# Separate per-engine event orders for VectorE and ScalarE in the attention phase

A Trainium2 kernel in raw Bass, reviewed for correctness before it was run.

## The reference

~~~python
import numpy as np
import jax
import jax.numpy as jnp
def _softmax(x, axis=-1):
    return jax.nn.softmax(x, axis=axis)
def _gelu(x):
    return jax.nn.gelu(x, approximate=True)
def _silu(x):
    return jax.nn.silu(x)
def _sigmoid(x):
    return jax.nn.sigmoid(x)
def _layernorm(x, axis=-1, eps=1e-05):
    m = jnp.mean(x, axis=axis, keepdims=True)
    v = jnp.var(x, axis=axis, keepdims=True)
    return (x - m) / jnp.sqrt(v + eps)
def _scatter_add(tgt, idx, src, axis=0):
    return tgt.at[idx].add(src)
def _segment_sum(src, seg, n):
    return jax.ops.segment_sum(src, seg, n)
kernel_name = 'mk_xattn_ffn_d1_seqx_r4_8020da'
def setup_inputs(seed: int=0):
    np.random.seed(seed)
    _w = jnp.asarray
    def _rec_inputs():
        import jax
        import jax.numpy as jnp
        _rk = jax.random.key(seed)
        x = -0.0002928 + 1 * jax.random.normal(jax.random.fold_in(_rk, 1), (2, 1024, 256), jnp.float32)
        _lenS = 1024 - jax.random.randint(jax.random.fold_in(_rk, 7), (2,), 0, max(1, 1024 // 4) + 1, jnp.int32)
        _lenS2 = 154 - jax.random.randint(jax.random.fold_in(_rk, 8), (2,), 0, max(1, 154 // 4) + 1, jnp.int32)
        _ctx_1024P = jax.random.normal(jax.random.fold_in(_rk, 11), (2, 16, 256), jnp.float32)
        _ctx_1024c = jax.random.dirichlet(jax.random.fold_in(_rk, 511), 0.3 * jnp.ones((16,), jnp.float32), (2, 154))
        _ctx_1024t = jnp.einsum('bsk,bkd->bsd', _ctx_1024c, _ctx_1024P)
        _ctx_1024t = _ctx_1024t * jax.lax.rsqrt(jnp.mean(jnp.square(_ctx_1024t)) + 1e-12) * 0.953939
        ctx_1024 = -1.39393e-06 + 0.999914 * (_ctx_1024t + 0.3 * jax.random.normal(jax.random.fold_in(_rk, 611), (2, 154, 256), jnp.float32))
        _validS = jnp.arange(1024)[None, :] < _lenS[:, None]
        _validS2 = jnp.arange(154)[None, :] < _lenS2[:, None]
        _causal = jnp.tril(jnp.ones((1024, 1024), dtype=bool))
        mask_1x1xSxS2_bk1 = jnp.broadcast_to(_validS2[0:1, None, None, :], (1, 1, 1024, 154))
        return (x, ctx_1024, mask_1x1xSxS2_bk1)
    x, ctx_1024, mask_1x1xSxS2_bk1 = _rec_inputs()
    def _L0_xattn_setup():
        import jax, jax.numpy as jnp
        import numpy as np
        import math
        B, S, D_EMB = (2, 512, 256)
        H, D_HEAD, D_OUT = (16, 64, 256)
        D_MID = H * D_HEAD
        NEG = jnp.float32(-1e+30)
        key = jax.random.key(seed)
        ks = jax.random.split(key, 11)
        sc = 0.02
        inp = {'x_q': jax.random.normal(ks[0], (B, S, D_EMB), jnp.float32), 'x_k': jax.random.normal(ks[1], (B, S, D_EMB), jnp.float32), 'x_v': jax.random.normal(ks[2], (B, S, D_EMB), jnp.float32), 'mask_mat': jnp.triu(jnp.ones((S, S), jnp.bool_), k=1)[None, None], 'Wq': jax.random.normal(ks[3], (D_EMB, D_MID), jnp.float32) * sc, 'bq': jnp.zeros((D_MID,), jnp.float32), 'Wk': jax.random.normal(ks[4], (D_EMB, D_MID), jnp.float32) * sc, 'bk': jnp.zeros((D_MID,), jnp.float32), 'Wv': jax.random.normal(ks[5], (D_EMB, D_MID), jnp.float32) * sc, 'bv': jnp.zeros((D_MID,), jnp.float32), 'Wo': jax.random.normal(ks[6], (D_MID, D_OUT), jnp.float32) * sc, 'bo': jnp.zeros((D_OUT,), jnp.float32)}
        return inp
    _L0_xattn_all = _L0_xattn_setup()
    _L0_xattn_in = {k: v for k, v in _L0_xattn_all.items() if k in ('Wq', 'bq', 'Wk', 'bk', 'Wv', 'bv', 'Wo', 'bo')}
    del _L0_xattn_all
    def _L0_ffn_setup():
        import jax, jax.numpy as jnp
        import numpy as np
        B, N, D = (4, 1024, 256)
        E, S, F = (16, 64, 512)
        DO = 256
        EPS = 1e-05
        def _layernorm(x, g, b):
            mu = jnp.mean(x, axis=-1, keepdims=True)
            var = jnp.mean(jnp.square(x - mu), axis=-1, keepdims=True)
            return (x - mu) * jax.lax.rsqrt(var + EPS) * g + b
        key = jax.random.key(seed)
        ks = jax.random.split(key, 8)
        d = {'x': jax.random.normal(ks[0], (B, N, D), dtype=jnp.float32), 'norm_g': jnp.ones((D,), jnp.float32), 'norm_b': jnp.zeros((D,), jnp.float32), 'slot_g': jnp.ones((D,), jnp.float32), 'slot_b': jnp.zeros((D,), jnp.float32), 'scale': jnp.ones((1,), jnp.float32), 'slot_embeds': jax.random.normal(ks[1], (E, S, D), jnp.float32) / np.sqrt(D), 'Wg': jax.random.normal(ks[2], (E, D, F), jnp.float32) * np.sqrt(2.0 / (D + F)), 'bg': jnp.zeros((E, F), jnp.float32), 'Wu': jax.random.normal(ks[3], (E, D, F), jnp.float32) * np.sqrt(2.0 / (D + F)), 'bu': jnp.zeros((E, F), jnp.float32), 'Wd': jax.random.normal(ks[4], (E, F, DO), jnp.float32) * np.sqrt(2.0 / (F + DO)), 'bd': jnp.zeros((E, DO), jnp.float32)}
        return d
    _L0_ffn_all = _L0_ffn_setup()
    _L0_ffn_in = {k: v for k, v in _L0_ffn_all.items() if k in ('norm_g', 'norm_b', 'slot_g', 'slot_b', 'scale', 'slot_embeds', 'Wg', 'bg', 'Wu', 'bu', 'Wd', 'bd')}
    del _L0_ffn_all
    return {'x': x, 'ctx_1024': ctx_1024, 'mask_1x1xSxS2_bk1': mask_1x1xSxS2_bk1, 'L0_xattn_Wq': _L0_xattn_in['Wq'], 'L0_xattn_bq': _L0_xattn_in['bq'], 'L0_xattn_Wk': _L0_xattn_in['Wk'], 'L0_xattn_bk': _L0_xattn_in['bk'], 'L0_xattn_Wv': _L0_xattn_in['Wv'], 'L0_xattn_bv': _L0_xattn_in['bv'], 'L0_xattn_Wo': _L0_xattn_in['Wo'], 'L0_xattn_bo': _L0_xattn_in['bo'], 'L0_ffn_norm_g': _L0_ffn_in['norm_g'], 'L0_ffn_norm_b': _L0_ffn_in['norm_b'], 'L0_ffn_slot_g': _L0_ffn_in['slot_g'], 'L0_ffn_slot_b': _L0_ffn_in['slot_b'], 'L0_ffn_scale': _L0_ffn_in['scale'], 'L0_ffn_slot_embeds': _L0_ffn_in['slot_embeds'], 'L0_ffn_Wg': _L0_ffn_in['Wg'], 'L0_ffn_bg': _L0_ffn_in['bg'], 'L0_ffn_Wu': _L0_ffn_in['Wu'], 'L0_ffn_bu': _L0_ffn_in['bu'], 'L0_ffn_Wd': _L0_ffn_in['Wd'], 'L0_ffn_bd': _L0_ffn_in['bd']}
def reference(x, ctx_1024, mask_1x1xSxS2_bk1, L0_xattn_Wq, L0_xattn_bq, L0_xattn_Wk, L0_xattn_bk, L0_xattn_Wv, L0_xattn_bv, L0_xattn_Wo, L0_xattn_bo, L0_ffn_norm_g, L0_ffn_norm_b, L0_ffn_slot_g, L0_ffn_slot_b, L0_ffn_scale, L0_ffn_slot_embeds, L0_ffn_Wg, L0_ffn_bg, L0_ffn_Wu, L0_ffn_bu, L0_ffn_Wd, L0_ffn_bd):
    import jax
    import jax.numpy as jnp
    def _L0_xattn_ref(x_q, x_k, x_v, mask_mat, Wq, bq, Wk, bk, Wv, bv, Wo, bo):
        import jax, jax.numpy as jnp
        import numpy as np
        import math
        B, S, D_EMB = (2, 512, 256)
        H, D_HEAD, D_OUT = (16, 64, 256)
        D_MID = H * D_HEAD
        NEG = jnp.float32(-1e+30)
        b, sq, _ = x_q.shape
        sk = x_k.shape[1]
        q = (x_q @ Wq + bq).reshape(b, sq, H, D_HEAD).transpose(0, 2, 1, 3)
        k = (x_k @ Wk + bk).reshape(b, sk, H, D_HEAD).transpose(0, 2, 1, 3)
        v = (x_v @ Wv + bv).reshape(b, sk, H, D_HEAD).transpose(0, 2, 1, 3)
        s0 = jnp.einsum('bhqd,bhkd->bhqk', q, k) / math.sqrt(D_HEAD)
        s0 = jnp.where(mask_mat, NEG, s0)
        p = jax.nn.softmax(s0, axis=-1)
        s1 = jnp.einsum('bhqk,bhkd->bhqd', p, v)
        s1 = s1.transpose(0, 2, 1, 3).reshape(b, sq, D_MID)
        return s1 @ Wo + bo
    def _L0_ffn_ref(x, norm_g, norm_b, slot_g, slot_b, scale, slot_embeds, Wg, bg, Wu, bu, Wd, bd):
        import jax, jax.numpy as jnp
        import numpy as np
        B, N, D = (4, 1024, 256)
        E, S, F = (16, 64, 512)
        DO = 256
        EPS = 1e-05
        def _layernorm(x, g, b):
            mu = jnp.mean(x, axis=-1, keepdims=True)
            var = jnp.mean(jnp.square(x - mu), axis=-1, keepdims=True)
            return (x - mu) * jax.lax.rsqrt(var + EPS) * g + b
        x = _layernorm(x, norm_g, norm_b)
        se = _layernorm(slot_embeds, slot_g, slot_b) * scale
        logits = jnp.einsum('bnd,esd->bnes', x, se)
        dispatch = jax.nn.softmax(logits, axis=1)
        combine = jax.nn.softmax(logits.reshape(x.shape[0], x.shape[1], -1), axis=-1)
        slots = jnp.einsum('bnd,bnes->besd', x, dispatch)
        gate = jax.nn.gelu(jnp.einsum('besd,edf->besf', slots, Wg) + bg[None, :, None, :], approximate=False)
        up = jnp.einsum('besd,edf->besf', slots, Wu) + bu[None, :, None, :]
        eout = jnp.einsum('besf,efo->beso', gate * up, Wd) + bd[None, :, None, :]
        eout = eout.reshape(eout.shape[0], -1, eout.shape[-1])
        return jnp.einsum('bns,bso->bno', combine, eout)
    x = x + _L0_xattn_ref(_layernorm(x, axis=-1), ctx_1024, ctx_1024, mask_1x1xSxS2_bk1, L0_xattn_Wq, L0_xattn_bq, L0_xattn_Wk, L0_xattn_bk, L0_xattn_Wv, L0_xattn_bv, L0_xattn_Wo, L0_xattn_bo)
    x = x + _L0_ffn_ref(_layernorm(x, axis=-1), L0_ffn_norm_g, L0_ffn_norm_b, L0_ffn_slot_g, L0_ffn_slot_b, L0_ffn_scale, L0_ffn_slot_embeds, L0_ffn_Wg, L0_ffn_bg, L0_ffn_Wu, L0_ffn_bu, L0_ffn_Wd, L0_ffn_bd)
    return x
_drawn_inputs = setup_inputs
def setup_inputs(seed=0):
    import zlib
    import numpy as np
    out = dict(_drawn_inputs(seed))
    spreads = {'L0_xattn_bq': (0.0, 0.8),
     'L0_xattn_bk': (0.0, 0.8),
     'L0_xattn_bv': (0.0, 0.1),
     'L0_xattn_bo': (0.0, 0.1),
     'L0_ffn_norm_g': (1.0, 0.2),
     'L0_ffn_norm_b': (0.0, 0.1),
     'L0_ffn_slot_g': (1.0, 0.2),
     'L0_ffn_slot_b': (0.0, 0.1),
     'L0_ffn_bg': (0.0, 0.1),
     'L0_ffn_bu': (0.0, 0.1),
     'L0_ffn_bd': (0.0, 0.1)}
    factors = {'L0_xattn_Wq': 6.072, 'L0_xattn_Wk': 5.753}
    for name, (base, spread) in spreads.items():
        noise = np.random.default_rng([zlib.crc32(name.encode()), seed]).standard_normal(out[name].shape)
        drawn = base * np.exp(spread * noise) if base else spread * noise
        out[name] = jnp.asarray(drawn.astype(out[name].dtype))
    for name, factor in factors.items():
        out[name] = (out[name] * factor).astype(out[name].dtype)
    return out
~~~

## The kernel before

This version passed the check below.

Parts that the change does not touch are left out, as marked.

~~~python
from contextlib import ExitStack
import concourse.bass as bass
from concourse import mybir
P = 128
F32 = mybir.dt.float32
F32R = mybir.dt.float32r
BF16 = mybir.dt.bfloat16
U8 = mybir.dt.uint8
ALU = mybir.AluOpType
ACT = mybir.ActivationFunctionType
AX = mybir.AxisListType.X
EPS = 1e-5
MASKED = -1e30
PASSES = ((0, 0), (0, 1), (1, 0))
def attention_schedule(groups, quads):
    steps = groups * quads
    order = [("LN", 0), ("XN", 0), ("xT", 0, 0), ("xT", 0, 1), ("Q", 0, 0), ("Q", 0, 1)]
    for n in range(steps + 2):
        g, q = divmod(n, quads)
        now, nxt, last, before = n < steps, n + 1 < steps, 1 <= n <= steps, n >= 2
        order += [("Q", n + 1, 0)] * nxt
        order += [("R", n - 1, 1)] * last
        order += [("S", n, 0, 0)] * now
        order += [("PV", n - 2, 0)] * before
        order += [("S", n, 0, 1)] * now
        order += [("T", n - 1, 0)] * last
        order += [("Q", n + 1, 1)] * nxt
        order += [("R", n, 0)] * now
        order += [("S", n, 1, 0)] * now
        order += [("T", n - 1, 1)] * last
        if q == 1 and g + 1 < groups:
            order += [("LN", g + 1)]
        order += [("PV", n - 2, 1)] * before
        order += [("S", n, 1, 1)] * now
        order += [("T", n - 1, 2)] * last
        if q == 1 and g >= 1:
            order += [("Y", g - 1, 0), ("Y", g - 1, 1)]
        if q == 1 and g + 1 < groups:
            order += [("XN", g + 1)]
        if q == quads - 2 and g + 1 < groups and now:
            order += [("xT", g + 1, 0), ("xT", g + 1, 1)]
    return order
def program(nc, io):
    x, ctx, mask = io["x"], io["ctx_1024"], io["mask_1x1xSxS2_bk1"]
    Wq, bq, Wk, bk = (io["L0_xattn_" + n] for n in ("Wq", "bq", "Wk", "bk"))
    Wv, bv, Wo, bo = (io["L0_xattn_" + n] for n in ("Wv", "bv", "Wo", "bo"))
    norm_g, norm_b, slot_g, slot_b = (io["L0_ffn_" + n] for n in ("norm_g", "norm_b", "slot_g", "slot_b"))
    scale, slot_embeds = io["L0_ffn_scale"], io["L0_ffn_slot_embeds"]
    Wg, bg, Wu, bu, Wd, bd = (io["L0_ffn_" + n] for n in ("Wg", "bg", "Wu", "bu", "Wd", "bd"))
    out, logits_dram = io["out"], io["logits"]
    B, N, D = x.shape
    SK = ctx.shape[1]
    DM = Wq.shape[1]
    DH = 64
    E, SLOTS, _ = slot_embeds.shape
    F = Wg.shape[2]
    KD = D // P
    TILES = B * N // P
    TB = N // P
    GROUPS = TILES // 2
    PAIRS = DM // P
    QUADS = PAIRS // 2
    TAIL = SK - P
    PK = 2 * SK
    T4 = 4 * TAIL
    ES = E * SLOTS
    ST = ES // P
    FT = F // P
    DN = D + 2
    assert D == 2 * P and DM == 1024 and ES == 1024 and F == 512 and B == 2 and T4 <= P
    prologue = [("cT", k) for k in range(KD)] + [("K", p) for p in range(PAIRS)] \
        + [("V", b, c, t) for b in range(B) for c in range(2) for t in range(2)]
    attention = attention_schedule(GROUPS, QUADS)
    logits = [("seT", t) for t in range(ST)] + [("N2", 0), ("N2", 1), ("N2", 2), ("x2T", 0)]
    for i in range(TILES):
        logits += [("x2T", i + 1)] * (i + 1 < TILES) + [("N2", i + 3)] * (i + 3 < TILES) + [("L", i)]
    slots = [("CM", b) for b in range(B)] + [("E", 0), ("E", 1), ("D", 0)]
    for n in range(B * ST):
        slots += [("E", n + 2)] * (n + 2 < B * ST) + [("D", n + 1)] * (n + 1 < B * ST) + [("sT", n)]
    experts = [("GU", 0)]
    for e in range(E):
        experts += [("GU", e + 1)] * (e + 1 < E) + [("HT", e), ("EO", e)]
    pieces = [(e, w) for e in range(2) for w in range(3)]
    for kind, e in experts:
        if e + 2 < E and kind == "GU":
            pieces += [(e + 2, 0), (e + 2, 1)]
        elif e + 2 < E and kind == "EO":
            pieces += [(e + 2, 2)]
    piece_no = {piece: i for i, piece in enumerate(pieces)}
    combine = [("C", 0), ("CT", 0, 0), ("CT", 0, 1)]
    for i in range(TILES):
        combine += [("C", i + 1), ("CT", i + 1, 0), ("CT", i + 1, 1)] * (i + 1 < TILES) + [("CO", i)]
    acc_no, t_no, s_no, high_no = {}, {}, {}, {}
    for ev in prologue + attention + logits + slots + experts + combine:
        if ev[0] in ("cT", "K", "V", "xT", "Q", "PV", "Y", "seT", "x2T", "D", "sT", "HT", "EO", "CO"):
            acc_no[ev] = len(acc_no)
        if ev[0] == "T":
            t_no[ev] = len(t_no)
        if ev[0] == "S":
            s_no[ev] = len(s_no)
        if ev[0] in ("cT", "xT", "Q", "PV", "seT", "x2T", "sT", "HT", "EO"):
            high_no[ev] = len(high_no)
    top = ExitStack()
    top.enter_context(nc.allow_non_contiguous_dma(reason="three bias vectors, one value a partition"))
    def sb(stack, name, shape, dt=F32):
        return stack.enter_context(nc.sbuf_tensor(name, shape, dt))
    def halves(stack, name, shape):
        return [sb(stack, name + "_high", shape, F32R), sb(stack, name + "_low", shape, F32R)]
    def sem(name):
        return top.enter_context(nc.semaphore(name))
    ident = sb(top, "ident", [P, P])
    ident16 = sb(top, "ident16", [P, P], BF16)
    ones = sb(top, "ones", [P, P])
    x1 = sb(top, "x1", [P, TILES, D])
    gain = sb(top, "gain", [P, D])
    shift = sb(top, "shift", [P, D])
    eps = sb(top, "eps", [P, 2])
    mhalf = sb(top, "mhalf", [P, ST])
    mv2 = sb(top, "mv2", [P, TILES, 2])
    rstd2 = sb(top, "rstd2", [P, TILES])
    neg_amax = sb(top, "neg_amax", [P, TILES])
    csum = sb(top, "csum", [P, TILES])
    crec = sb(top, "crec", [P, TILES])
    att = ExitStack()
    bo_b = sb(att, "bo_b", [P, D])
    bq_c = sb(att, "bq_c", [P, PAIRS])
    bk_c = sb(att, "bk_c", [P, PAIRS])
    bv_c = sb(att, "bv_c", [P, PAIRS])
    maskb = sb(att, "maskb", [P, TB, SK], BF16)
    wkq = halves(att, "wkq", [P, KD, DM])
    wvo = halves(att, "wvo", [P, 2 * DM])
    wv = [w[:, :].rearrange("p (k n) -> p k n", k=KD) for w in wvo]
    wo = [w[:, :].rearrange("p (k n) -> p k n", k=PAIRS) for w in wvo]
    kbd = halves(att, "kbd", [P, B, PAIRS, PK])
    vm = halves(att, "vm", [P, B, PAIRS, 3 * DH])
    vt = halves(att, "vt", [T4, B, QUADS, 4 * DH])
    xn = sb(att, "xn", [P, 2, D])
    bst = sb(att, "bst", [P, 2, 6])
    bmv = sb(att, "bmv", [P, 2, 2])
    rstd = sb(att, "rstd", [P, 2, 2])
    bst2 = sb(att, "bst2", [P, 6])
    norm2 = sb(att, "norm2", [P, 6, 2])
    nmax = sb(att, "nmax", [P, 2, 2])
    psums = sb(att, "psums", [P, 2, 2, 2])
    prec = sb(att, "prec", [P, 2, 2, 2])
    xT = halves(att, "xT", [P, KD, 2 * P])
    pro = ExitStack()
    wraw = sb(pro, "wraw", [P, 2, 2 * DM])
# ... lines 149 to 198 left out
    RAW = 6
# ... lines 200 to 202 left out
    BW = 2 * F + D
# ... lines 204 to 216 left out
    ps = top.enter_context(nc.psum_tensor("ps", [P, 8, 512], F32))
    def acc(no):
        return ps[:, 4 + no % 4, :]
    d_ctx, d_bk, d_x, d_small, d_mask, d_gain, d_se = (sem(s) for s in (
        "d_ctx", "d_bk", "d_x", "d_small", "d_mask", "d_gain", "d_se"))
# ... lines 222 to 250 left out
    ATT_END = acc_no[("Y", GROUPS - 1, 1)] + 1
    SLOTS_END = acc_no[("sT", B * ST - 1)] + 1
    EXPERTS_END = acc_no[("EO", E - 1)] + 1
    def wait_used(eng, ev):
        eng.wait_ge(acc_free, acc_no[ev] + 1)
    def wait_done(eng, ev):
        eng.wait_ge(acc_full, acc_no[ev] + 1)
    def weight_piece(e, w):
        return [(w_gu[s][:, e % 2, w] if w < 2 else w_d[s][:, e % 2]) for s in range(2)]
    block = top.enter_context(nc.Block())
    @block.sync
    def _(sp):
        sp.dma_start(ctx_main[:], ctx[:, 0:P].rearrange("b p d -> p b d")).then_inc(d_ctx, 16)
        sp.dma_start(ctx_tail[:], ctx[:, P:SK].rearrange("b p d -> p b d")).then_inc(d_ctx, 16)
        weights = [w.rearrange("(k p) n -> p k n", p=P) for w in (Wk, Wv, Wq, Wo)]
        def load_weights(i):
            if i >= 2:
                sp.wait_ge(split_high, i - 1)
# ... lines 269 to 295 left out
        sp.wait_ge(d_lst, 16 * TILES)
        for bias, at in ((bg, 0), (bu, F), (bd, 2 * F)):
            sp.dma_start(b_raw[:, at:at + bias.shape[1]], bias).then_inc(d_bias, 16)
        for i, (e, w) in enumerate(pieces):
            if i >= RAW:
                sp.wait_ge(w_high, i - RAW + 1)
# ... lines 302 to 320 left out
    @block.gpsimd
    def _(pool):
        steps = [0]
        def link(ins):
            steps[0] += 1
            ins.then_inc(pool_step, 1)
# ... lines 327 to 337 left out
        pool.wait_ge(d_small, 48)
        for ev in attention:
            if ev[0] == "LN":
                g = ev[1]
# ... lines 342 to 372 left out
        pool.wait_ge(acc_free, ATT_END)
        pool.wait_ge(d_gain, 32)
        pool.wait_ge(se_var, 1)
        link(pool.tensor_tensor(srs[:, 0], smv[:, :, 1], eps[:, 0:1].to_broadcast([P, ST]), ALU.add))
        pool.tensor_tensor(srs[:, 1], srs[:, 0], mhalf[:], ALU.pow).then_inc(se_rstd, 1)
        for ev in logits:
            if ev[0] == "N2":
                i = ev[1]
                pool.wait_ge(x2_centered, i + 1)
                link(pool.tensor_tensor(x2f[:, i % 3], x2f[:, i % 3], gain[:], ALU.mult))
                pool.tensor_tensor(x2f[:, i % 3], x2f[:, i % 3], shift[:], ALU.add).then_inc(x2_ready, 1)
            elif ev[0] == "x2T":
                i = ev[1]
                pool.wait_ge(x2_high, i + 1)
                pool.tensor_tensor(x2[1][:, i, 0:D], x2f[:, i % 3], x2[0][:, i, 0:D], ALU.subtract).then_inc(x2_low, 1)
        for ev in slots:
            if ev[0] == "E":
                n = ev[1]
                b, t = divmod(n, ST)
                pool.wait_ge(cm_ready, B)
                if n >= 2:
                    pool.wait_ge(d_low, n - 1)
                pool.tensor_tensor(disp_f[:, n % 2], lsb[:, b * TB:(b + 1) * TB, t * P:(t + 1) * P],
                                   nb_b[:, b, t * P:(t + 1) * P].unsqueeze(1).to_broadcast([P, TB, P]), ALU.add)\
                    .then_inc(d_shift, 1)
        pool.wait_ge(acc_free, SLOTS_END)
        for e in range(E):
            i = piece_no[e, 2]
            pool.wait_ge(w_high, i + 1)
            high, low = weight_piece(e, 2)
            pool.tensor_tensor(low, w_raw[:, i % RAW].rearrange("p (k n) -> p k n", k=FT), high, ALU.subtract)\
                .then_inc(down_low, 1)
    @block.scalar
    def _(act):
        def high_half(ev, dst, src, bias=0.0):
            wait_done(act, ev)
            act.activation(dst, src, ACT.Identity, bias=bias).then_inc(acc_high, 1)
        def split_weights(i, dst):
            act.wait_ge(d_w[i], 16)
            act.copy(dst, wraw[:, i % 2]).then_inc(split_high, 1)
        split_weights(0, wkq[0][:].rearrange("p k n -> p (k n)"))
        act.wait_ge(d_bk, 16)
        for ev in prologue:
            no = acc_no[ev]
            if ev[0] == "cT":
                high_half(ev, cT[0][:, ev[1]], acc(no)[:, 0:B * SK].rearrange("p (b s) -> p b s", b=B))
                if ev[1] == KD - 1:
                    split_weights(1, wvo[0][:])
            elif ev[0] == "K":
                p = ev[1]
                act.wait_ge(k_ready, p + 1)
                act.copy(kbd[0][0:DH, :, p, 0:SK], k_f[0:DH, p % 2])
                act.copy(kbd[0][DH:P, :, p, SK:PK], k_f[DH:P, p % 2]).then_inc(k_high, 1)
            else:
                _, b, c, t = ev
                if t == 0:
                    wait_done(act, ev)
                    act.copy(vm[0][:, b, 4 * c:4 * c + 4, :].rearrange("p q (a d) -> p q a d", a=3)[:, :, 0:3:2],
                             acc(no).rearrange("p (q a d) -> p q a d", q=4, a=2)).then_inc(v_high, 1)
                else:
                    act.wait_ge(v_ready, b * 2 + c + 1)
                    act.copy(vt[0][:, b, 2 * c:2 * c + 2, :], v_f[:]).then_inc(v_high, 1)
        wait_done(act, ("K", PAIRS - 1))
        split_weights(2, wkq[0][:].rearrange("p k n -> p (k n)"))
        wait_done(act, prologue[-1])
        split_weights(3, wvo[0][:])
        act.wait_ge(split_low, 4)
        act.wait_ge(v_low, 2 * B)
        act.wait_ge(mask_ready, 1)
        act.wait_ge(d_small, 48)
        for ev in attention:
            no = acc_no.get(ev)
            if ev[0] == "xT":
                high_half(ev, xT[0][:, ev[2]], acc(no)[:, 0:2 * P])
            elif ev[0] == "Q":
                _, n, pp = ev
                p = 2 * (n % QUADS) + pp
                high_half(ev, qT[0][:, n % 2, pp], acc(no)[:, 0:2 * P], bq_c[:, p:p + 1])
            elif ev[0] == "S":
                _, n, pp, j = ev
                s = s_no[ev]
                act.wait_ge(s_max, s + 1)
                if n >= 1:
                    act.wait_ge(norm_ready, 2 * (n - 1) + pp + 1)
                for h in range(2):
                    ins = act.activation(expo[:, pp, j, h, :], ps[:, s % 2, h * SK:(h + 1) * SK], ACT.Exp,
                                         bias=nmax[:, s % 2, h:h + 1],
                                         accum_out=psums[:, pp, j, h:h + 1])
                ins.then_inc(s_exp, 1)
            elif ev[0] == "T":
                _, n, t = ev
                k = t_no[ev]
                act.wait_ge(t_full, k + 1)
                if n >= 2:
                    wait_done(act, ("PV", n - 2, 1))
                rows, tiles = (P, 2) if t < 2 else (T4, 1)
                act.copy(pT[0][0:rows, n % 2, 2 * t:2 * t + tiles],
                         ps[0:rows, 2 + k % 2, 0:tiles * 2 * P].rearrange("p (t n) -> p t n", t=tiles))\
                    .then_inc(t_high, 1)
            elif ev[0] == "PV":
                _, n, pp = ev
                p = 2 * (n % QUADS) + pp
                high_half(ev, oT[0][:, p], acc(no)[:, 0:2 * P], bv_c[:, p:p + 1])
        act.wait_ge(acc_free, ATT_END)
        for ev in logits:
            no = acc_no.get(ev)
            if ev[0] == "seT":
                t = ev[1]
                high_half(ev, seT[0][:, :, t * P:(t + 1) * P], acc(no)[:, 0:2 * P].rearrange("p (k s) -> p k s", k=KD))
            elif ev[0] == "x2T":
                i = ev[1]
                high_half(ev, x2T[0][:, i % 2], acc(no)[:, 0:2 * P].rearrange("p (k s) -> p k s", k=KD))
                act.copy(x2[0][:, i, 0:D], x2f[:, i % 3]).then_inc(x2_high, 1)
            elif ev[0] == "L":
                i = ev[1]
                act.wait_ge(l_full, i + 1)
                act.copy(lsb[:, i].rearrange("p (c n) -> p c n", c=2), ps[:, 2 * (i % 2):2 * (i % 2) + 2, :])\
                    .then_inc(l_ready, 1)
        for ev in slots:
            no = acc_no.get(ev)
            if ev[0] == "CM":
                b = ev[1]
                act.wait_ge(cm_bcast, b + 1)
                act.copy(nb_b[:, b].rearrange("p (c n) -> p c n", c=2), ps[:, 0:2, :]).then_inc(cm_ready, 1)
            elif ev[0] == "E":
                n = ev[1]
                act.wait_ge(d_shift, n + 1)
                act.activation(disp_f[:, n % 2], disp_f[:, n % 2], ACT.Exp).then_inc(d_exp, 1)
                if n >= 3:
                    wait_done(act, ("D", n - 3))
                act.wait_ge(d_exp, n + 1)
                act.copy(disp[0][:, n % 3], disp_f[:, n % 2]).then_inc(d_high, 1)
            elif ev[0] == "sT":
                b, t = divmod(ev[1], ST)
                wait_done(act, ev)
                for k in range(KD):
                    ins = act.copy(sT[0][:, k, 2 * t:2 * t + 2, b, :],
                                   acc(no)[:, k * P:(k + 1) * P].rearrange("p (e s) -> p e s", e=2))
                ins.then_inc(acc_high, 1)
        act.wait_ge(acc_free, SLOTS_END)
        act.wait_ge(d_lst, 16 * TILES)
        def weights_high(e, w):
            i = piece_no[e, w]
            act.wait_ge(d_raw[i % RAW], 16 * (i // RAW + 1))
# ... lines 517 to 525 left out
        for ev in experts:
            no = acc_no.get(ev)
            if ev[0] == "GU":
                e = ev[1]
# ... lines 530 to 566 left out
    def _(dve):
        steps = [0]
        def link(ins):
            steps[0] += 1
            ins.then_inc(dve_step, 1)
            dve.wait_ge(dve_step, steps[0])
        def low_half(ev, dst, src, high, bias=None):
            dve.wait_ge(acc_high, high_no[ev] + 1)
            if bias is None:
                dve.tensor_tensor(dst, src, high, ALU.subtract).then_inc(acc_free, 1)
            else:
                dve.scalar_tensor_tensor(out=dst, in0=src, scalar=bias, in1=high, op0=ALU.add, op1=ALU.subtract)\
                    .then_inc(acc_free, 1)
        dve.memset(eps[:], EPS)
        dve.memset(mhalf[:], -0.5)
        dve.memset(ones[:], 1.0)
        dve.memset(kbd[0][:].bitcast(F32), 0.0)
        dve.memset(kbd[1][:].bitcast(F32), 0.0)
        dve.memset(vm[0][:].bitcast(F32), 0.0)
        dve.memset(vm[1][:].bitcast(F32), 0.0).then_inc(const_dve, 1)
        def split_weights(i, high, low):
            dve.wait_ge(split_high, i + 1)
            dve.tensor_tensor(low, wraw[:, i % 2], high, ALU.subtract).then_inc(split_low, 1)
        flat = [w[:].rearrange("p k n -> p (k n)") for w in wkq]
        split_weights(0, flat[0], flat[1])
        dve.wait_ge(d_bk, 16)
        dve.wait_ge(const_pool, 2)
        for ev in prologue:
            no = acc_no[ev]
            if ev[0] == "cT":
                k = ev[1]
                low_half(ev, cT[1][:, k], acc(no)[:, 0:B * SK].rearrange("p (b s) -> p b s", b=B), cT[0][:, k])
                if k == KD - 1:
                    wait_used(dve, ev)
                    for s in range(2):
                        for kk in range(KD):
                            ins = dve.tensor_copy(cT4[s][:, kk],
                                                  cT[s][:, kk, :, P:SK].unsqueeze(2).to_broadcast([P, B, 4, TAIL]))
                    ins.then_inc(cT4_ready, 1)
                    split_weights(1, wvo[0][:], wvo[1][:])
            elif ev[0] == "K":
                p = ev[1]
                wait_done(dve, ev)
                if p >= 2:
                    dve.wait_ge(k_low, p - 1)
                dve.tensor_scalar(k_f[:, p % 2], acc(no)[:, 0:B * SK].rearrange("p (b s) -> p b s", b=B),
                                  bk_c[:, p:p + 1], DH ** -0.5, ALU.add, ALU.mult).then_inc(k_ready, 1)
                dve.wait_ge(k_high, p + 1)
                dve.tensor_tensor(kbd[1][0:DH, :, p, 0:SK], k_f[0:DH, p % 2], kbd[0][0:DH, :, p, 0:SK], ALU.subtract)\
                    .then_inc(acc_free, 1)
                dve.tensor_tensor(kbd[1][DH:P, :, p, SK:PK], k_f[DH:P, p % 2], kbd[0][DH:P, :, p, SK:PK], ALU.subtract)\
                    .then_inc(k_low, 1)
            else:
                _, b, c, t = ev
                m = 4 * b + 2 * c + t
                if t == 0:
                    src = acc(no).rearrange("p (q a d) -> p q a d", q=4, a=2)
                    view = [v[:, b, 4 * c:4 * c + 4, :].rearrange("p q (a d) -> p q a d", a=3)[:, :, 0:3:2] for v in vm]
                    dve.wait_ge(v_high, m + 1)
                    dve.tensor_tensor(view[1], src, view[0], ALU.subtract).then_inc(acc_free, 1)
                else:
                    wait_done(dve, ev)
                    if m >= 2:
                        dve.wait_ge(v_low, m // 2)
                    dve.tensor_tensor(v_f[:], acc(no)[0:T4, :].rearrange("p (q n) -> p q n", q=2),
                                      quad_mask[:].rearrange("p a d -> p (a d)").unsqueeze(1).to_broadcast([T4, 2, 4 * DH]),
                                      ALU.mult).then_inc(v_ready, 1)
                    dve.wait_ge(v_high, m + 1)
                    dve.tensor_tensor(vt[1][:, b, 2 * c:2 * c + 2, :], v_f[:], vt[0][:, b, 2 * c:2 * c + 2, :],
                                      ALU.subtract).then_inc(v_low, 1)
                    dve.wait_ge(v_low, m // 2 + 1)
                    dve.engine_nop().then_inc(acc_free, 1)
        dve.wait_ge(d_mask, 16)
        dve.tensor_scalar(maskb[:], mask_u8[:], MASKED, None, ALU.mult).then_inc(mask_ready, 1)
        split_weights(2, flat[0], flat[1])
        split_weights(3, wvo[0][:], wvo[1][:])
        dve.wait_ge(split_low, 4)
        dve.wait_ge(mask_ready, 1)
        dve.wait_ge(d_small, 48)
        for ev in attention:
            no = acc_no.get(ev)
            if ev[0] == "LN":
                g = ev[1]
                dve.wait_ge(d_x, 16 if g == 0 else 32)
                for j in range(2):
                    ins = dve.bn_stats(bst[:, j], x1[:, 2 * g + j])
                link(ins)
                for j in range(2):
                    ins = dve.bn_aggr(bmv[:, j], bst[:, j])
                ins.then_inc(var_ready, 1)
            elif ev[0] == "XN":
                g = ev[1]
                dve.wait_ge(rstd_ready, g + 1)
                dve.wait_ge(var_ready, g + 1)
                if g:
                    wait_done(dve, ("xT", g - 1, 1))
                for j in range(2):
                    ins = dve.tensor_scalar(xn[:, j], x1[:, 2 * g + j], bmv[:, j, 0:1], rstd[:, 1, j:j + 1],
                                            ALU.subtract, ALU.mult)
                ins.then_inc(xn_ready, 1)
            elif ev[0] == "xT":
                low_half(ev, xT[1][:, ev[2]], acc(no)[:, 0:2 * P], xT[0][:, ev[2]])
            elif ev[0] == "Q":
                _, n, pp = ev
                p = 2 * (n % QUADS) + pp
                low_half(ev, qT[1][:, n % 2, pp], acc(no)[:, 0:2 * P], qT[0][:, n % 2, pp], bq_c[:, p:p + 1])
            elif ev[0] == "S":
                s = s_no[ev]
                dve.wait_ge(s_full, s + 1)
                dve.tensor_reduce(nmax[:, s % 2], ps[:, s % 2, 0:PK].rearrange("p (h k) -> p h k", h=2), AX, ALU.max,
                                  negate=True).then_inc(s_max, 1)
            elif ev[0] == "R":
                _, n, pp = ev
                dve.wait_ge(s_exp, s_no[("S", n, pp, 1)] + 1)
                if n >= 1:
                    dve.wait_ge(norm_ready, 2 * (n - 1) + pp + 1)
                dve.reciprocal(prec[:, pp], psums[:, pp]).then_inc(recip_ready, 1)
            elif ev[0] == "T":
                _, n, t = ev
                k = t_no[ev]
                dve.wait_ge(t_high, k + 1)
                rows, tiles = (P, 2) if t < 2 else (T4, 1)
                dve.tensor_tensor(pT[1][0:rows, n % 2, 2 * t:2 * t + tiles],
                                  ps[0:rows, 2 + k % 2, 0:tiles * 2 * P].rearrange("p (t n) -> p t n", t=tiles),
                                  pT[0][0:rows, n % 2, 2 * t:2 * t + tiles], ALU.subtract).then_inc(t_free, 1)
            elif ev[0] == "PV":
                _, n, pp = ev
                p = 2 * (n % QUADS) + pp
                low_half(ev, oT[1][:, p], acc(no)[:, 0:2 * P], oT[0][:, p], bv_c[:, p:p + 1])
            elif ev[0] == "Y":
                _, g, j = ev
                i = 2 * g + j
                wait_done(dve, ev)
                dve.wait_ge(xbo_ready, g + 1)
                dve.tensor_tensor(x1[:, i], acc(no)[:, 0:D], x1[:, i], ALU.add).then_inc(acc_free, 1)
                wait_used(dve, ev)
                link(dve.bn_stats(bst2[:], x1[:, i]))
                dve.bn_aggr(mv2[:, i], bst2[:]).then_inc(mv2_ready, 1)
        dve.wait_ge(acc_free, ATT_END)
        dve.wait_ge(mv2_ready, TILES)
        dve.memset(x2[0][:, :, D:D + 1].bitcast(F32), 1.0)
        dve.memset(x2[0][:, :, D + 1:DN].bitcast(F32), 0.0)
        dve.memset(x2[1][:, :, D:DN].bitcast(F32), 0.0).then_inc(const_dve, 1)
        dve.wait_ge(d_se, 64)
        for t in range(ST):
            ins = dve.bn_stats(sst[:, t], se[:, t])
        link(ins)
        for t in range(ST):
            ins = dve.bn_aggr(smv[:, t], sst[:, t])
        ins.then_inc(se_var, 1)
# ... lines 717 to 724 left out
        for ev in logits:
            no = acc_no.get(ev)
            if ev[0] == "seT":
                t = ev[1]
# ... lines 729 to 752 left out
        for ev in slots:
            no = acc_no.get(ev)
            if ev[0] == "CM":
                b = ev[1]
# ... lines 757 to 775 left out
            elif ev[0] == "sT":
                b, t = divmod(ev[1], ST)
                dve.wait_ge(acc_high, high_no[ev] + 1)
                for k in range(KD):
                    at = (slice(None), k, slice(2 * t, 2 * t + 2), b)
                    ins = dve.tensor_tensor(sT[1][at], acc(no)[:, k * P:(k + 1) * P].rearrange("p (e s) -> p e s", e=2),
                                            sT[0][at], ALU.subtract)
                ins.then_inc(acc_free, 1)
        dve.wait_ge(acc_free, SLOTS_END)
# ... lines 785 to 790 left out
        dve.wait_ge(const_dve, 3)
        def weights_low(e):
            for w in range(2):
                i = piece_no[e, w]
# ... lines 795 to 802 left out
        for ev in experts:
            no = acc_no.get(ev)
            e = ev[1]
            if ev[0] == "GU":
# ... lines 807 to 816 left out
            else:
                dve.wait_ge(acc_high, high_no[ev] + 1)
                for b in range(B):
                    at = (slice(64 * (e % 2), 64 * (e % 2) + 64), b, e // 2)
                    ins = dve.tensor_tensor(eo[1][at], acc(no)[64 * b:64 * b + 64, 0:D], eo[0][at], ALU.subtract)
                ins.then_inc(acc_free, 1)
        for ev in combine:
# ... lines 824 to 828 left out
            elif ev[0] == "CT":
                _, i, c = ev
                k = 2 * i + c
                dve.wait_ge(ct_high, k + 1)
                at = (slice(None), i % 2, slice(4 * c, 4 * c + 4))
                dve.tensor_tensor(combT[1][at].rearrange("p t n -> p (t n)"), ps[:, k % 4, :],
                                  combT[0][at].rearrange("p t n -> p (t n)"), ALU.subtract).then_inc(ct_low, 1)
            elif ev[0] == "CO":
                i = ev[1]
# ... lines 838 to 846 left out
    @block.tensor
    def _(pe):
        def bank(ev):
            no = acc_no[ev]
            if no >= 4:
                pe.wait_ge(acc_free, no - 3)
            return acc(no)
        pe.wait_ge(const_pool, 2)
        pe.wait_ge(const_dve, 1)
        pe.wait_ge(d_ctx, 32)
        for ev in prologue:
# ... lines 858 to 864 left out
            elif ev[0] == "K":
                p = ev[1]
                if p == 0:
                    pe.wait_ge(split_low, 1)
                    wait_used(pe, ("cT", KD - 1))
                for n, (s, m) in enumerate(PASSES):
                    for k in range(KD):
                        ins = pe.matmul(dst[:, 0:B * SK], wkq[s][:, k, p * P:(p + 1) * P],
                                        cT[m][:, k].rearrange("p b s -> p (b s)"),
                                        start=(n == 0 and k == 0), stop=(n == 2 and k == KD - 1))
            else:
# ... lines 876 to 879 left out
                rows = P if t == 0 else T4
                for n, (s, m) in enumerate(PASSES):
                    for k in range(KD):
                        lhs = cT[s][:, k, b, 0:P] if t == 0 else cT4[s][:, k, b].rearrange("p a t -> p (a t)")
                        ins = pe.matmul(dst[0:rows, :], lhs, wv[m][:, k, c * F:(c + 1) * F],
                                        start=(n == 0 and k == 0), stop=(n == 2 and k == KD - 1))
            ins.then_inc(acc_full, 1)
        for ev in attention:
            if ev[0] == "xT":
                _, g, k = ev
                dst = bank(ev)
# ... lines 891 to 894 left out
            elif ev[0] == "Q":
# ... lines 896 to 898 left out
                dst = bank(ev)
                wait_used(pe, ("xT", g, 1))
                if n == 0:
                    pe.wait_ge(split_low, 3)
                for r, (s, m) in enumerate(PASSES):
                    for k in range(KD):
                        ins = pe.matmul(dst[:, 0:2 * P], wkq[s][:, k, p * P:(p + 1) * P], xT[m][:, k],
                                        start=(r == 0 and k == 0), stop=(r == 2 and k == KD - 1))
                ins.then_inc(acc_full, 1)
            elif ev[0] == "S":
# ... lines 909 to 919 left out
                pe.matmul(dst.rearrange("p (h k) -> p h k", h=2), ident16[:],
                          maskb[:, tile % TB].unsqueeze(1).to_broadcast([P, 2, SK]), start=True, stop=False)
                for r, (s, m) in enumerate(PASSES):
                    ins = pe.matmul(dst, qT[s][:, n % 2, pp, j * P:(j + 1) * P], kbd[m][:, b, p],
                                    start=False, stop=(r == 2))
                ins.then_inc(s_full, 1)
            elif ev[0] == "T":
# ... lines 927 to 939 left out
                ins.then_inc(t_full, 1)
            elif ev[0] == "PV":
                _, n, pp = ev
                g, q = divmod(n, QUADS)
# ... lines 944 to 946 left out
                if n == 0:
                    pe.wait_ge(v_low, 2 * B)
                for r, (s, m) in enumerate(PASSES):
                    for h in range(2):
                        pe.matmul(dst[:, 0:2 * P], vm[s][:, b, p, h * DH:h * DH + P], pT[m][:, n % 2, 2 * pp + h],
# ... lines 952 to 955 left out
            elif ev[0] == "Y":
                _, g, j = ev
                dst = bank(ev)
                for p in range(PAIRS):
                    if p >= PAIRS - 2:
                        wait_used(pe, ("PV", QUADS * g + QUADS - 1, p - PAIRS + 2))
                    if g == 0 and p == 0:
                        pe.wait_ge(split_low, 4)
                    for r, (s, m) in enumerate(PASSES):
                        ins = pe.matmul(dst[:, 0:D], oT[s][:, p, j * P:(j + 1) * P], wo[m][:, p],
                                        start=(p == 0 and r == 0), stop=(p == PAIRS - 1 and r == 2))
                ins.then_inc(acc_full, 1)
        pe.wait_ge(acc_free, ATT_END)
        for ev in logits:
# ... lines 970 to 983 left out
            elif ev[0] == "L":
# ... lines 985 to 988 left out
                for c in range(2):
                    for r, (s, m) in enumerate(PASSES):
                        for k in range(KD):
                            ins = pe.matmul(ps[:, 2 * (i % 2) + c, :], x2T[s][:, i % 2, k],
# ... lines 993 to 996 left out
        for ev in slots:
# ... lines 998 to 1013 left out
            elif ev[0] == "D":
# ... lines 1015 to 1018 left out
                if n == 0:
                    pe.wait_ge(x2_low, TILES)
                    pe.wait_ge(const_dve, 2)
                for r, (s, m) in enumerate(PASSES):
                    for i in range(TB):
                        ins = pe.matmul(dst[:, 0:DN], disp[s][:, n % 3, i], x2[m][:, b * TB + i],
# ... lines 1025 to 1034 left out
        for ev in experts:
            e = ev[1]
            if ev[0] == "GU":
# ... lines 1038 to 1041 left out
                for w in range(2):
                    dst = ps[:, 2 * (e % 2) + w, :]
                    pe.matmul(dst, b_pick[:, e], b_row[:, w * F:(w + 1) * F], start=True, stop=False)
                    for r, (s, m) in enumerate(PASSES):
                        for k in range(KD):
                            ins = pe.matmul(dst, sT[s][:, k, e].rearrange("p b s -> p (b s)"), w_gu[m][:, e % 2, w, k],
# ... lines 1048 to 1055 left out
            else:
# ... lines 1057 to 1059 left out
                pe.matmul(dst[:, 0:D], b_pick[:, e], b_row[:, 2 * F:BW], start=True, stop=False)
                for r, (s, m) in enumerate(PASSES):
                    for f in range(FT):
                        ins = pe.matmul(dst[:, 0:D], hT[s][:, e % 2, f], w_d[m][:, e % 2, f],
                                        start=False, stop=(r == 2 and f == FT - 1))
                ins.then_inc(acc_full, 1)
        for ev in combine:
# ... lines 1067 to 1078 left out
            elif ev[0] == "CO":
# ... lines 1080 to 1083 left out
                wait_used(pe, ("EO", E - 1))
                for r, (s, m) in enumerate(PASSES):
                    for t in range(ST):
                        ins = pe.matmul(dst[:, 0:D], combT[s][:, i % 2, t], eo[m][:, b, t],
# ... lines 1088 to 1090 left out
_INS = ['x', 'ctx_1024', 'mask_1x1xSxS2_bk1', 'L0_xattn_Wq', 'L0_xattn_bq', 'L0_xattn_Wk', 'L0_xattn_bk',
# ... lines 1092 to 1094 left out
def kernel(**inputs):
# ... lines 1096 to 1101 left out
    for name in _INS:
        a = _np.ascontiguousarray(inputs[name])
        arrays[f"in_{name}_dram"] = a
        io[name] = nc.dram_tensor(f"in_{name}_dram", a.shape, _mybir.dt.from_np(a.dtype), kind="ExternalInput").ap()
    shape = inputs["x"].shape
    slots = inputs["L0_ffn_slot_embeds"].shape
    io["out"] = nc.dram_tensor("out_0_dram", shape, _mybir.dt.float32, kind="ExternalOutput").ap()
    io["logits"] = nc.dram_tensor("logits_dram", (shape[0] * shape[1], slots[0] * slots[1]),
                                  _mybir.dt.float32, kind="Internal").ap()
    program(nc, io)
    r = _run(nc, [arrays], core_ids=[0])
    return r.results[0]["out_0_dram"]
~~~

## The change

The attention phase walked one shared event list on every engine, so VectorE reached a PSUM evacuation and stalled until ScalarE had written its high half. The change gives VectorE and ScalarE their own orders, derived from the shared list by a helper `later` that shifts chosen event kinds by a fractional number of places. VectorE takes the low halves of Q, PV, T and xT a little later, so that the next score maximum can run first. TensorE and GpSimd keep the original order, and all semaphore numbering still comes from it.

~~~diff
--- before.py
+++ after.py
@@ -9,8 +9,9 @@
 ALU = mybir.AluOpType
 ACT = mybir.ActivationFunctionType
 AX = mybir.AxisListType.X
 EPS = 1e-5
+DVE_LAG, ACT_LAG, R_LAG = 1.5, 0.5, 1
 MASKED = -1e30
 PASSES = ((0, 0), (0, 1), (1, 0))
 def attention_schedule(groups, quads):
     steps = groups * quads
@@ -39,8 +40,11 @@
             order += [("XN", g + 1)]
         if q == quads - 2 and g + 1 < groups and now:
             order += [("xT", g + 1, 0), ("xT", g + 1, 1)]
     return order
+def later(order, by):
+    at = [i + by.get(ev[0], 0) for i, ev in enumerate(order)]
+    return [order[i] for i in sorted(range(len(order)), key=lambda i: (at[i], i))]
 def program(nc, io):
     x, ctx, mask = io["x"], io["ctx_1024"], io["mask_1x1xSxS2_bk1"]
     Wq, bq, Wk, bk = (io["L0_xattn_" + n] for n in ("Wq", "bq", "Wk", "bk"))
     Wv, bv, Wo, bo = (io["L0_xattn_" + n] for n in ("Wv", "bv", "Wo", "bo"))
@@ -70,8 +74,10 @@
     assert D == 2 * P and DM == 1024 and ES == 1024 and F == 512 and B == 2 and T4 <= P
     prologue = [("cT", k) for k in range(KD)] + [("K", p) for p in range(PAIRS)] \
         + [("V", b, c, t) for b in range(B) for c in range(2) for t in range(2)]
     attention = attention_schedule(GROUPS, QUADS)
+    attention_dve = later(attention, {"Q": DVE_LAG, "PV": DVE_LAG, "T": DVE_LAG, "xT": DVE_LAG, "R": R_LAG})
+    attention_act = later(attention, {"S": ACT_LAG})
     logits = [("seT", t) for t in range(ST)] + [("N2", 0), ("N2", 1), ("N2", 2), ("x2T", 0)]
     for i in range(TILES):
         logits += [("x2T", i + 1)] * (i + 1 < TILES) + [("N2", i + 3)] * (i + 3 < TILES) + [("L", i)]
     slots = [("CM", b) for b in range(B)] + [("E", 0), ("E", 1), ("D", 0)]
@@ -439,9 +445,9 @@
         act.wait_ge(split_low, 4)
         act.wait_ge(v_low, 2 * B)
         act.wait_ge(mask_ready, 1)
         act.wait_ge(d_small, 48)
-        for ev in attention:
+        for ev in attention_act:
             no = acc_no.get(ev)
             if ev[0] == "xT":
                 high_half(ev, xT[0][:, ev[2]], acc(no)[:, 0:2 * P])
             elif ev[0] == "Q":
@@ -642,9 +648,9 @@
         split_weights(3, wvo[0][:], wvo[1][:])
         dve.wait_ge(split_low, 4)
         dve.wait_ge(mask_ready, 1)
         dve.wait_ge(d_small, 48)
-        for ev in attention:
+        for ev in attention_dve:
             no = acc_no.get(ev)
             if ev[0] == "LN":
                 g = ev[1]
                 dve.wait_ge(d_x, 16 if g == 0 else 32)
~~~

## The check

The check is the build for the chip, then a run in the instruction-level simulator with its race detector on. The run must end, and the outputs must be finite and agree with the reference within bounds. The ways it can end:

A. it passes
B. a data race: two accesses to the same memory (SBUF, PSUM or DRAM) that nothing orders, a PSUM bank conflict among them
C. a semaphore race: a wait that different increments can meet, or an increment or clear that is not ordered with a wait and can change what the wait sees
D. deadlock or hang: instructions wait on each other for ever, whether the build finds the cycle, the simulator stops, or the run times out
E. NaN or inf turns up in an output or on the way
F. wrong values: finite, but they differ from the reference by more than the check allows
G. a read of memory that was never written or still holds another tile's data, or an access out of bounds
H. the build refuses the kernel: no space, an operand or instruction that the hardware rules do not allow, or a check of the builder such as low-precision accumulation
I. the chip stops the program with an error

## The review, before the run

The semaphore numbers still come from `attention`. A reordered engine is therefore safe only if it keeps the order of events that share a counter, and never waits on an event that needs its own postponed work.

**ScalarE order.** `later(attention, {"S": ACT_LAG})` puts S at i+0.5, still before i+1. The order is unchanged.

**VectorE, steady state.** A Q, PV, T or xT at index i sorts at i+1.5, so it passes the event at i+1 only if that is S, LN, XN or Y. R at i+1 sorts at i+2 and is not passed. R also ties with the unshifted event after it, and the index keeps R first.
- One step becomes Q0, R, S00, S01, PV0, T0, Q1, R, S10, T1, S11, PV1, T2.
- S01 before PV0 is safe: TensorE's S01 does not need this PV's low half, and ScalarE's PV copy does not need S01.
- S11 before PV1 is safe for the same reason.
- LN before T1, and XN before T2 in the first group, wait on nothing that T produces.

**Buffers.**
- `acc` banks: TensorE reuses one after `pe.wait_ge(acc_free, no - 3)`. This stays sound while VectorE increments in acc order.
- `pT`: ScalarE waits for `("PV", n - 2, 1)` before overwriting, and VectorE follows `t_high`.
- `qT`, `xT`, `oT`: each high half follows `acc_full`, hence earlier TensorE readers. Each low half follows `acc_high`.
- `nmax`, `psums`, `prec`: the relative order of S and R is unchanged, and so are the `norm_ready` waits.
- Shapes, dtypes, initialisation and arithmetic are untouched.

**`acc_free` order around Y.** Y has no lag, while PV has 1.5. In an ordinary step with q == 1 the list reads PV1, S11, T2, Y0, Y1. With PV1 at i, it sorts at i+1.5 and Y0 at i+3, so PV1 stays first. T2 lands between Y0 and Y1, which is harmless.

**The drain step is different.** B·N/P gives 16 tiles, so GROUPS = 8, QUADS = 4, steps = 32 and the last n is 33. There `now`, `nxt` and `last` are all false, so S11 and T2 vanish. The list ends PV(31,0), PV(31,1), Y(7,0), Y(7,1). For length L the sort keys are:
- PV(31,0): L−4+1.5 = L−2.5
- PV(31,1): L−3+1.5 = L−1.5
- Y(7,0): L−2
- Y(7,1): L−1

VectorE's order is therefore PV(31,0), **Y(7,0), PV(31,1)**, Y(7,1).

The prologue has 2 + 8 + 8 = 18 acc events. Attention adds 16 xT, 64 Q, 64 PV and 16 Y. So PV(31,0) is 174, PV(31,1) is 175, Y(7,0) is 176 and ATT_END is 178.
- VectorE finishes PV(31,0), leaving `acc_free` at 175. It then enters Y(7,0), whose `wait_done(dve, ev)` needs `acc_full` ≥ 177.
- TensorE has issued PV(31,1), so `acc_full` reaches 176. In Y(7,0) at p = 7 it executes `wait_used(pe, ("PV", QUADS * g + QUADS - 1, p - PAIRS + 2))`, which needs `acc_free` ≥ 176.
- The next increments on VectorE, Y(7,0)'s own and that of the low half of PV(31,1), both sit behind Y(7,0)'s blocked `wait_done`. TensorE raises `acc_full` only on Y(7,0)'s last matmul, after this wait.

This is a two-engine cycle. ScalarE has finished its PV(31,1) copy and waits with GpSimd for `acc_free` ≥ 178. No other engine increments either semaphore at this point. The wait does not depend on timing, so it happens on every run.

Nothing earlier appears to fail first. Until this point the `acc_free` increments keep list order, so no bank is released early and no race is exposed. The hang comes before any wrong output can be compared.

The place deserving least trust is the tail of `attention_dve`, where PV is shifted by `DVE_LAG` and Y is not. Lagging Y too, or leaving the drain steps unshifted, would keep the order.

A 2%, B 2%, C 1%, D 93%, E 0.5%, F 0.5%, G 0.5%, H 0.5%, I 0%.

Forecast: D

## The result

The version deadlocked.

~~~text
DeadlockException: Deadlock detected!
simulate(): machine quiescent with 47 timeline(s) still parked — deadlock:
  core 0 I-2057: parked on SemWait { wait: SyncWait { sync_type: semaphore, id: 129, ant_name: Some("acc_free"), wait_mode: sem_ge_imm, wait_value: Some(178), wait_reg: None }, receive_overhead_ns: 4 }
  core 0 I-3915: parked on SemWait { wait: SyncWait { sync_type: semaphore, id: 127, ant_name: Some("acc_full"), wait_mode: sem_ge_imm, wait_value: Some(177), wait_reg: None }, receive_overhead_ns: 11 }
  core 0 I-723: parked on SemWait { wait: SyncWait { sync_type: semaphore, id: 151, ant_name: Some("mv2_ready"), wait_mode: sem_ge_imm, wait_value: Some(16), wait_reg: None }, receive_overhead_ns: 35 }
  core 0 I-725: parked on DeviceAcquire { device: Engine { engine: Pool, component: WAIT_STAGE }, role: OTHER, parts: DeviceParts { mask: 65535, mode: 0 } }
  core 0 I-727: parked on DeviceAcquire { device: Engine { engine: Pool, component: WAIT_STAGE }, role: OTHER, parts: DeviceParts { mask: 65535, mode: 0 } }
  core 0 I-729: parked on DeviceAcquire { device: Engine { engine: Pool, component: WAIT_STAGE }, role: OTHER, parts: DeviceParts { mask: 65535, mode: 0 } }
  core 0 I-72: parked on SemWait { wait: SyncWait { sync_type: semaphore, id: 129, ant_name: Some("acc_free"), wait_mode: sem_ge_imm, wait_value: Some(178), wait_reg: None }, receive_overhead_ns: 0 }
  core 0 I-731: parked on DeviceAcquire { device: Engine { engine: Pool, component: WAIT_STAGE }, role: OTHER, parts: DeviceParts { mask: 65535, mode: 0 } }
  core 0 I-733: parked on DeviceAcquire { device: Engine { engine: Pool, component: WAIT_STAGE }, role: OTHER, parts: DeviceParts { mask: 65535, mode: 0 } }
  core 0 I-735: parked on DeviceAcquire { device: Engine { engine: Pool, component: WAIT_STAGE }, role: OTHER, parts: DeviceParts { mask: 65535, mode: 0 } }
  core 0 I-738: parked on DeviceAcquire { device: Engine { engine: Pool, component: WAIT_STAGE }, role: OTHER, parts: DeviceParts { mask: 65535, mode: 0 } }
  core 0 I-7797: parked on DeviceAcquire { device: Engine { engine: PE, component: WAIT_STAGE }, role: OTHER, parts: DeviceParts { mask: 65535, mode: 0 } }
  core 0 I-7797: parked on SemWait { wait: SyncWait { sync_type: semaphore, id: 129, ant_name: Some("acc_free"), wait_mode: sem_ge_imm, wait_value: Some(176), wait_reg: None }, receive_overhead_ns: 29 }
  core 0 I-7798: parked on DeviceAcquire { device: Engine { engine: PE, component: WAIT_STAGE }, role: OTHER, parts: DeviceParts { mask: 65535, mode: 0 } }
[cut]
~~~

## The repair

A later version passed the same check. Against the failing version:

~~~diff
--- before.py
+++ after.py
@@ -4,19 +4,19 @@
 P = 128
 F32 = mybir.dt.float32
 F32R = mybir.dt.float32r
 BF16 = mybir.dt.bfloat16
 U8 = mybir.dt.uint8
 ALU = mybir.AluOpType
 ACT = mybir.ActivationFunctionType
 AX = mybir.AxisListType.X
 EPS = 1e-5
-DVE_LAG, ACT_LAG, R_LAG = 1.5, 0.5, 1
+DVE_LAG, ACT_LAG, R_LAG = 0, 1.5, 2.5
 MASKED = -1e30
 PASSES = ((0, 0), (0, 1), (1, 0))
 def attention_schedule(groups, quads):
     steps = groups * quads
     order = [("LN", 0), ("XN", 0), ("xT", 0, 0), ("xT", 0, 1), ("Q", 0, 0), ("Q", 0, 1)]
     for n in range(steps + 2):
         g, q = divmod(n, quads)
         now, nxt, last, before = n < steps, n + 1 < steps, 1 <= n <= steps, n >= 2
         order += [("Q", n + 1, 0)] * nxt
~~~

## Why

The fault is the pair of lines `attention_dve = later(attention, {"Q": DVE_LAG, "PV": DVE_LAG, "T": DVE_LAG, "xT": DVE_LAG, "R": R_LAG})` and `DVE_LAG, ACT_LAG, R_LAG = 1.5, 0.5, 1`. They delay VectorE's PV events but not its Y events. TensorE keeps the unshifted list, and `acc_no` still numbers events from that list.

In the steady state with q == 1, PV1 is followed by S11 and T2 before Y0, so a lag of 1.5 places does not carry PV1 past Y0. The drain steps are shorter. There are 8 groups and 4 quads, so the last n is 33, where `now`, `nxt` and `last` are all false. The list then ends PV(31,0), PV(31,1), Y(7,0), Y(7,1). For list length L the sort keys are L−2.5, L−1.5, L−2 and L−1. VectorE therefore runs PV(31,0), Y(7,0), PV(31,1), Y(7,1).

The prologue has 18 accumulator events. Attention adds 16 xT, 64 Q, 64 PV and 16 Y, which brings the total to 178. The last four events have numbers 174 to 177.

Code order on TensorE: the PV(31,1) matmuls come first, then Y(7,0). Inside Y(7,0), at p = 7, stands `wait_used(pe, ("PV", QUADS * g + QUADS - 1, p - PAIRS + 2))`, which needs `acc_free` ≥ 176. The `acc_full` increment of Y(7,0) comes only after that wait.

Code order on VectorE: Y(7,0) comes first, with `wait_done(dve, ev)` needing `acc_full` ≥ 177. Both Y(7,0)'s own `acc_free` increment and the PV(31,1) low half, either of which would raise `acc_free` from 175 to 176, come after that wait.

So TensorE waits for an increment that stands behind VectorE's wait, and VectorE waits for an increment that stands behind TensorE's. The tool reports both: I-7797 parked on `acc_free` 176 and I-3915 parked on `acc_full` 177. The waits on `acc_free` 178 and `mv2_ready` 16 are consequences, because both need the last Y events to finish on VectorE.

In the repair the cure is `DVE_LAG` going from 1.5 to 0. VectorE's accumulator events then keep list order, so PV(31,1) is evacuated before Y(7,0). This removes the cycle itself and does not merely quiet the checker. It does so by giving up the deferral of low halves. `later` has no guard, so a nonzero PV lag of this size could bring the fault back.

`ACT_LAG` 1.5 and `R_LAG` 2.5 have nothing to do with the cycle. S and R carry no `acc_free` increment, and neither kind stands in the last step. The old values 0.5 and 1 left both kinds where they were: a shift of 0.5 does not reach the next place, and where a shift of 1 gives a tie, the sort by index keeps R first. The `DVE_LAG` change alone would thus give the orders of the version before the change, which passed. It was not run on its own.

Lagging Y by the same amount would also keep PV before Y. That is not run. The cut log does not settle which engine owns each wait on 178, nor what the unprinted timelines hold.

## On a chip

The chip would hang as well, because both waits are real semaphore waits whose increments each stand behind the other wait in an in-order program, whatever the timing. This rests on the code and on the Trainium skill's "Debugging Trainium Hangs" page, which lists an unsatisfiable set of semaphore waits as a cause of a hang; no chip run is shown.

## The review in hindsight

The review was right in letter and cause. The deciding step was to stop reasoning from the steady state and write out the drain step: "There `now`, `nxt` and `last` are all false, so S11 and T2 vanish." Sorting the last four keys then exposed Y(7,0) ahead of PV(31,1). Counting accumulator events gave 176 and 177, the very values in the tool's message.

One side remark is not borne out as worded. The review put GpSimd with ScalarE at `acc_free` ≥ 178. The log shows I-723 parked on `mv2_ready` 16, numbered next to a run of instructions queued on the Pool wait stage, so GpSimd probably stood there. GpSimd's code around that point is partly left out above, so this could not have been read. It does not affect the cycle.

The review's proposed fix, lagging Y too or leaving the drain unshifted, differs from the repair, which set the PV lag to zero. Its proposal is not run.

## What to carry to other kernels

When one engine gets a reordered copy of a shared event list while semaphore numbers still come from the original, check that every pair of events sharing a counter keeps its order on that engine. Do this in the ramp and drain trips as well as the steady state: here the spacing events that kept PV ahead of Y disappeared in the last trip. For each event moved earlier relative to another, ask whether its producer first needs the event it passed.
